# A change to a kernel

A Trainium2 kernel in Tile for eight cores. Each change is traced through the code before it is run; then its result is given, and at the end why.

## The inputs

From the reference program:

~~~python
kernel_name = 'mk_xattn_ffn_d1_seqx_r4_939086'
~~~

The reference program's inputs, by name, type and shape, before any split over the cores:

~~~text
x: bfloat16 [16, 128, 256]
ctx_1024: bfloat16 [16, 128, 256]
L0_xattn_w_q: bfloat16 [256, 256]
L0_xattn_w_kv: bfloat16 [256, 32]
L0_xattn_w_concat: bfloat16 [256, 256]
L0_ffn_attn_nw: bfloat16 [256]
L0_ffn_attn_nb: bfloat16 [256]
L0_ffn_wg: bfloat16 [256, 8]
L0_ffn_inter_w: bfloat16 [8, 256, 1024]
L0_ffn_inter_b: bfloat16 [8, 1024]
L0_ffn_output_w: bfloat16 [8, 1024, 256]
L0_ffn_output_b: bfloat16 [8, 256]
L0_ffn_res_inter_w: bfloat16 [256, 1024]
L0_ffn_res_inter_b: bfloat16 [1024]
L0_ffn_res_output_w: bfloat16 [1024, 256]
L0_ffn_res_output_b: bfloat16 [256]
L0_ffn_res_coef: bfloat16 [256, 2]
~~~

## The kernel

This version passes the check below.

~~~python
import concourse.bass as bass
from concourse import mybir
F32 = mybir.dt.float32
BF = mybir.dt.bfloat16
FP = mybir.dt.float16
U32 = mybir.dt.uint32
AF = mybir.ActivationFunctionType
ALU = mybir.AluOpType
AX = mybir.AxisListType
EIGHT = ("core_a", "core_b", "hbm")
def input_shard_spec():
    return {
        "x": (EIGHT, None, None),
        "ctx_1024": (EIGHT, None, None),
        "L0_ffn_inter_w": (EIGHT, None, None),
        "L0_ffn_inter_b": (EIGHT, None),
        "L0_ffn_output_w": (EIGHT, None, None),
        "L0_ffn_output_b": (EIGHT, None),
    }
def kernel(tc, ins, outs):
    nc = tc.nc
    v, s, g, pe = nc.vector, nc.scalar, nc.gpsimd, nc.tensor
    out = outs[0]
    from contextlib import ExitStack
    y_rows = nc.dram_tensor("y_rows", [2048, 256], FP, kind="Internal")
    with ExitStack() as st:
        cst = st.enter_context(tc.sbuf_pool(name="cst", bufs=1))
        psp = st.enter_context(tc.psum_pool(name="psp", bufs=1))
        st.enter_context(tc.manual_schedule(engines={mybir.EngineType.PE, mybir.EngineType.Activation, mybir.EngineType.DVE, mybir.EngineType.Pool}))
        def ct(shape, dt, name):
            return cst.tile(shape, dt, name=name)
        B = [psp.tile([128, 512], F32, name=f"B{i}")[:] for i in range(8)]
        MM = pe.matmul
        x_sb = ct([128, 2, 256], BF, "x_sb")
        c_sb = ct([128, 2, 256], BF, "c_sb")
        wq_raw = ct([128, 2, 256], BF, "wq_raw")
        wkv = ct([128, 2, 32], BF, "wkv")
        wc = ct([128, 2, 256], BF, "wc")
        gb16 = ct([128, 2, 2], BF, "gb16")
        wgc16 = ct([128, 2, 10], BF, "wgc16")
        rw1 = ct([128, 2, 1024], BF, "rw1")
        rw2 = ct([128, 8, 256], BF, "rw2")
        ew1 = ct([128, 2, 1024], BF, "ew1")
        ew2 = ct([128, 8, 256], BF, "ew2")
        hb2 = ct([128, 128], BF, "hb2")
        hb1 = ct([128, 128], BF, "hb1")
        rb2 = ct([128, 256], BF, "rb2")
        eb2 = ct([128, 256], BF, "eb2")
        nc.sync.dma_start(out=x_sb[:, 0], in_=ins["x"][0])
        s.dma_start(out=c_sb[:], in_=ins["ctx_1024"].rearrange("b p f -> p b f"))
        s.dma_start(out=x_sb[:, 1], in_=ins["x"][1])
        nc.sync.dma_start(out=wkv[:], in_=ins["L0_xattn_w_kv"].rearrange("(k p) f -> p k f", p=128))
        nc.sync.dma_start(out=wq_raw[:], in_=ins["L0_xattn_w_q"].rearrange("(k p) f -> p k f", p=128))
        tc.keep_in_program_order(s.preload_act_table_set("natural_log_exp_and_others"))
        nc.sync.dma_start(out=wc[:], in_=ins["L0_xattn_w_concat"].rearrange("(k p) f -> p k f", p=128))
        nc.sync.dma_start(out=gb16[:, 0, :], in_=ins["L0_ffn_attn_nw"].rearrange("(k p) -> p k", p=128))
        nc.sync.dma_start(out=wgc16[:, :, 0:8], in_=ins["L0_ffn_wg"].rearrange("(k p) f -> p k f", p=128))
        nc.sync.dma_start(out=wgc16[:, :, 8:10], in_=ins["L0_ffn_res_coef"].rearrange("(k p) f -> p k f", p=128))
        nc.sync.dma_start(out=gb16[:, 1, :], in_=ins["L0_ffn_attn_nb"].rearrange("(k p) -> p k", p=128))
        nc.sync.dma_start(out=rw1[:], in_=ins["L0_ffn_res_inter_w"].rearrange("(k p) f -> p k f", p=128))
        for q in range(4):
            nc.sync.dma_start(out=hb1[32 * q : 32 * q + 4, :], in_=ins["L0_ffn_res_inter_b"].rearrange("(a c p) -> a c p", a=2, p=128)[q % 2])
            nc.sync.dma_start(out=hb2[32 * q : 32 * q + 4, :], in_=ins["L0_ffn_inter_b"].rearrange("o (a c p) -> (o a) c p", a=2, p=128)[q % 2])
        nc.sync.dma_start(out=ew1[:], in_=ins["L0_ffn_inter_w"][0].rearrange("(k p) f -> p k f", p=128))
        nc.sync.dma_start(out=ew2[:], in_=ins["L0_ffn_output_w"][0].rearrange("(k p) f -> p k f", p=128))
        nc.sync.dma_start(out=rw2[:], in_=ins["L0_ffn_res_output_w"].rearrange("(k p) f -> p k f", p=128))
        nc.sync.dma_start(out=rb2[:], in_=ins["L0_ffn_res_output_b"].rearrange("(o f) -> o f", o=1).to_broadcast([128, 256]))
        nc.sync.dma_start(out=eb2[:], in_=ins["L0_ffn_output_b"][:, :].to_broadcast([128, 256]))
        idb = ct([128, 128], BF, "idb")
        g.memset(idb[:], 1.0)
        g.affine_select(out=idb[:], in_=idb[:], pattern=[[-1, 128]], compare_op=ALU.is_equal, fill=0.0, base=0, channel_multiplier=1)
        ones_b = ct([128, 256], BF, "ones_b")
        v.memset(ones_b[:], 1.0)
        pid = v.partition_id()
        def warm(n, bank):
            for _ in range(n):
                MM(B[bank][:, 272:512], lhsT=ones_b[:, 0:128], rhs=ones_b[:, 0:240], start=True, stop=True)
        warm(11, 7)
        wqp = ct([128, 2, 16, 32], BF, "wqp")
        wkr = ct([128, 2, 4, 32], BF, "wkr")
        negm = ct([128, 2, 4, 4], FP, "negm")
        vaug = ct([128, 2, 17], FP, "vaug")
        v.memset(wkr[:], 0.0)
        v.memset(wqp[:], 0.0)
        v.memset(vaug[:], 1.0)
        eps = ct([128, 2], F32, "eps")
        v.memset(eps[:, 0:1], 1e-5)
        v.memset(eps[:, 1:2], 1e-17)
        y_my = [ct([128, 256], FP, f"y_my{b}") for b in range(2)]
        y_all = [y_rows[:, :].rearrange("(b r p) f -> b p r f", b=2, p=128)[b] for b in range(2)]
        m_my = ct([128, 16], BF, "m_my")
        m_all = ct([128, 8, 16], BF, "m_all")
        eo_my = [[ct([128, 128], FP, f"eo_my{h}{d}") for d in range(2)] for h in range(2)]
        eo_all = [ct([128, 8, 256], FP, f"eo_all{h}") for h in range(2)]
        o_my = [[ct([128, 128], BF, f"o_my{b}{d}") for d in range(2)] for b in range(2)]
        o_all = [ct([128, 8, 256], BF, f"o_all{b}") for b in range(2)]
        cc = st.enter_context(
            tc.collective(
                replica_groups=[list(range(8))],
                shared_outs=[t[:] for t in (m_all, *eo_all, *o_all)] + y_all,
                sems=11,
            )
        )
        nsem = [0]
        def gather(dst, src):
            sem = cc.sems[nsem[0]]
            nsem[0] += 1
            inc = cc.remote_dma_broadcast_einops(dst, src, remote_sem=sem, repeat="R p f -> S p R f")
            cc.wait_inc(sem, inc, acquire=[dst])
        wt = ct([128, 2, 20], F32, "wt")
        wth = ct([128, 2, 2, 20], FP, "wth")
        wcen = ct([128, 2, 10], F32, "wcen")
        wsp = ct([128, 2, 2, 10], FP, "wsp")
        wwsp = ct([128, 2, 2, 10], FP, "wwsp")
        gb = ct([128, 2, 2], F32, "gb")
        cmb = ct([128, 20], F32, "cmb")
        cmn = ct([128, 10], F32, "cmn")
        gw, nb = gb[:, 0, :], gb[:, 1, :]
        g.tensor_copy(gb[:], gb16[:])
        for i in range(2):
            g.tensor_tensor(wt[:, :, 10 * i : 10 * i + 10], wgc16[:], gb[:, i].unsqueeze(2).to_broadcast([128, 2, 10]), op=ALU.mult)
        g.tensor_copy(wth[:, :, 0], wt[:])
        g.tensor_tensor(wth[:, :, 1], wt[:], wth[:, :, 0], op=ALU.subtract)
        cT = ct([128, 2, 2, 128], BF, "cT")
        bs = ct([128, 2, 6], F32, "bs")
        mv = ct([128, 2, 2], F32, "mv")
        rs = ct([128, 2], F32, "rs")
        xn = ct([128, 2, 256], FP, "xn")
        xnT = ct([128, 2, 2, 128], FP, "xnT")
        qT = ct([128, 2, 512], FP, "qT")
        kT = ct([128, 256], FP, "kT")
        wcT = ct([128, 2, 2, 128], BF, "wcT")
        xrT = ct([128, 2, 2, 128], BF, "xrT")
        for b in range(2):
            for k in range(2):
                MM(B[0][:, 256 * k + 128 * b : 256 * k + 128 * b + 128], lhsT=c_sb[:, b, 128 * k : 128 * k + 128], rhs=idb[:], start=True, stop=True)
        warm(2, 7)
        def moments(b):
            v.bn_stats(bs[:, b], x_sb[:, b])
            v.bn_aggr(mv[:, b], bs[:, b])
        def ln0(b):
            s.activation(rs[:, b : b + 1], mv[:, b, 1:2], AF.Ln, bias=eps[:, 0:1])
        def exp0(b):
            s.activation(rs[:, b : b + 1], rs[:, b : b + 1], AF.Exp, scale=-0.5)
        def normed(b, dst):
            v.tensor_scalar(xn[:, b], x_sb[:, b], mv[:, b, 0:1], rs[:, b : b + 1], op0=ALU.subtract, op1=ALU.mult)
            for k in range(2):
                MM(dst[:, 128 * k : 128 * k + 128], lhsT=xn[:, b, 128 * k : 128 * k + 128], rhs=idb[:], start=True, stop=True)
        def queries(b, dsts):
            for gi in range(4):
                for k in range(2):
                    MM(dsts[gi], lhsT=wqp[:, k, 4 * gi : 4 * gi + 4].rearrange("p a b -> p (a b)"), rhs=xnT[:, b, k], start=k == 0, stop=k == 1)
        def scores(b, js):
            for gi in range(4):
                for j in js:
                    MM(B[j][:, 128 * gi : 128 * gi + 128], lhsT=qT[32 * j : 32 * j + 16, b, 128 * gi : 128 * gi + 128], rhs=kT[32 * j : 32 * j + 16, 128 * b : 128 * b + 128], start=True, stop=True)
        moments(0)
        ln0(0)
        exp0(0)
        v.tensor_copy(wkr[:, :, :, 0:16], wkv[:, :, 0:16].unsqueeze(2).to_broadcast([128, 2, 4, 16]))
        s.copy(cT[:].rearrange("p k b f -> p (k b f)"), B[0])
        normed(0, B[1])
        v.tensor_single_scalar(wqp[:].rearrange("p k h d -> p (k h) d")[:, :, 0:16], wq_raw[:].rearrange("p k (h d) -> p (k h) d", d=16), 0.25, op=ALU.mult)
        moments(1)
        s.copy(xnT[:, 0].rearrange("p k f -> p (k f)"), B[1][:, 0:256])
        for k in range(2):
            MM(B[3][:, 0:256], lhsT=wkr[:, k].rearrange("p a b -> p (a b)"), rhs=cT[:, k].rearrange("p b f -> p (b f)"), start=k == 0, stop=k == 1)
        ln0(1)
        s.copy(kT[:], B[3][:, 0:256])
        exp0(1)
        qp = [B[4 + gi][:, 0:128] for gi in range(4)]
        queries(0, qp)
        vp = B[6][:, 256:288]
        for b in range(2):
            for k in range(2):
                MM(vp[:, 16 * b : 16 * b + 16], lhsT=cT[:, k, b], rhs=wkv[:, k, 16:32], start=k == 0, stop=k == 1)
        for gi in range(4):
            (s.copy, v.tensor_copy)[gi % 2](qT[:, 0, 128 * gi : 128 * gi + 128], qp[gi])
        s.copy(vaug[:, :, 0:16], vp.rearrange("p (b d) -> p b d", b=2))
        scores(0, range(4))
        normed(1, B[7][:, 256:512])
        s.copy(xnT[:, 1].rearrange("p k f -> p (k f)"), B[7][:, 256:512])
        P = ct([128, 2, 4, 512], FP, "P")
        o = ct([128, 2, 16, 16], FP, "o")
        rd = ct([128, 2, 16], F32, "rd")
        oT = ct([128, 2, 2, 128], FP, "oT")
        def maximum(b, j):
            v.tensor_reduce(negm[:, b, j], B[j].rearrange("p (g k) -> p g k", g=4), axis=AX.X, op=ALU.max, negate=True)
        def main(b, j):
            MM(B[4 + j], lhsT=kT[32 * j : 32 * j + 16, 128 * b : 128 * b + 128], rhs=qT[32 * j : 32 * j + 16, b], start=True, stop=False)
        def shift(b, j):
            for gi in range(4):
                MM(B[4 + j][:, 128 * gi : 128 * gi + 128], lhsT=negm[:, b, j, gi : gi + 1].to_broadcast([128, 128]), rhs=idb[:], start=False, stop=gi == 3)
            s.activation(P[:, b, j], B[4 + j], AF.Exp)
        def o3(b):
            return B[b][:, 0:272].rearrange("p (h d) -> p h d", d=17)
        def values(b, js):
            for j in js:
                for gi in range(4):
                    MM(o3(b)[:, 4 * gi + j, :], lhsT=P[:, b, j, 128 * gi : 128 * gi + 128], rhs=vaug[:, b], start=True, stop=True)
        def normalise(b):
            v.reciprocal(rd[:, b], o3(b)[:, :, 16])
            v.tensor_tensor(o[:, b], o3(b)[:, :, 0:16], rd[:, b].unsqueeze(2).to_broadcast([128, 16, 16]), op=ALU.mult)
        x1 = [B[3][:, 0:256], B[6][:, 0:256]]
        raw = [B[4][:, 0:10], B[7][:, 0:10]]
        ops = [B[2][:, 0:256], B[5][:, 0:256]]
        def own_logits(b):
            for k in range(2):
                for i in range(2):
                    MM(raw[b], lhsT=xrT[:, b, k], rhs=wsp[:, k, i], start=k == 0 and i == 0, stop=False)
        def attended(b):
            for k in range(2):
                MM(x1[b], lhsT=oT[:, b, k], rhs=wc[:, k, :], start=False, stop=k == 1)
        def attended_logits(b):
            for k in range(2):
                for i in range(2):
                    MM(raw[b], lhsT=oT[:, b, k], rhs=wwsp[:, k, i], start=False, stop=k == 1 and i == 1)
        def turn_o(b):
            ov = o[:, b].rearrange("p h d -> p (h d)")
            for k in range(2):
                MM(ops[b][:, 128 * k : 128 * k + 128], lhsT=ov[:, 128 * k : 128 * k + 128], rhs=idb[:], start=True, stop=True)
        bs2 = ct([128, 2, 6], F32, "bs2")
        mv2 = ct([128, 2, 2], F32, "mv2")
        s12 = ct([128, 2], F32, "s12")
        s1 = ct([128, 2], F32, "s1")
        L = ct([128, 2, 10], F32, "L")
        mx = ct([128, 2, 8], F32, "mx")
        ix = ct([128, 2, 8], U32, "ix")
        def stats(b):
            v.bn_stats(bs2[:, b], x1[b])
            v.bn_aggr(mv2[:, b], bs2[:, b])
        def inv_std(b):
            s.activation(s12[:, b : b + 1], mv2[:, b, 1:2], AF.Ln, bias=eps[:, 1:2], scale=1.0 + 1e-12)
            s.activation(s12[:, b : b + 1], s12[:, b : b + 1], AF.Exp, scale=-0.5)
        def gate_in(b):
            v.scalar_tensor_tensor(L[:, b], raw[b], s12[:, b : b + 1], cmb[:, 10:20], op0=ALU.mult, op1=ALU.add)
        def gate_max(b):
            v.max(mx[:, b], L[:, b, 0:8])
        def gate_index(b):
            v.max_index(ix[:, b], mx[:, b], L[:, b, 0:8])
        def gate_mask(b):
            v.tensor_tensor(m_my[:, 8 * b : 8 * b + 8], iota8[:], ix[:, b, 0:1].to_broadcast([128, 8]), op=ALU.is_equal)
        cm = ct([128, 2], F32, "cm")
        ms = ct([128, 2], F32, "ms")
        aT = ct([128, 2, 2, 128], BF, "aT")
        yT = [[B[0][:, 0:128], B[1][:, 0:128]], [B[0][:, 128:256], B[0][:, 256:384]]]
        def turned_y(b):
            for k in range(2):
                MM(yT[b][k], lhsT=y_my[b][:, 128 * k : 128 * k + 128], rhs=idb[:], start=True, stop=True)
        def tokens(b):
            v.tensor_scalar(y_my[b][:], x1[b], mv2[:, b, 0:1], s12[:, b : b + 1], op0=ALU.subtract, op1=ALU.mult)
        for j in range(3):
            main(0, j)
        queries(1, [B[7][:, 128 * gi : 128 * gi + 128] for gi in range(4)])
        s.copy(qT[:, 1], B[7])
        maximum(0, 0)
        shift(0, 0)
        tri = ct([128, 128], BF, "tri")
        g.memset(tri[:], 1.0)
        g.affine_select(out=tri[:], in_=tri[:], pattern=[[1, 128]], compare_op=ALU.is_ge, fill=0.0, base=0, channel_multiplier=-1)
        iota8 = ct([128, 8], U32, "iota8")
        g.iota(iota8[:], pattern=[[1, 8]], base=0, channel_multiplier=0)
        iotas = ct([32, 256], FP, "iotas")
        g.iota(iotas[:], pattern=[[1, 256]], base=0, channel_multiplier=0, allow_small_or_imprecise_dtypes=True)
        islot = ct([128, 2], F32, "islot")
        g.iota(islot[:], pattern=[[128, 2]], base=0, channel_multiplier=1, allow_small_or_imprecise_dtypes=True)
        iotak = ct([128, 16], F32, "iotak")
        g.iota(iotak[:], pattern=[[128, 16]], base=1, channel_multiplier=1, allow_small_or_imprecise_dtypes=True)
        steps = ct([32, 132], FP, "steps")
        odd = ct([32, 1], U32, "odd")
        g.iota(odd[:], pattern=[[0, 1]], base=0, channel_multiplier=1)
        below = ct([128, 128], BF, "below")
        g.memset(below[:], 1.0)
        g.affine_select(out=below[:], in_=below[:], pattern=[[-1, 128]], compare_op=ALU.is_gt, fill=0.0, base=0, channel_multiplier=1)
        mine = ct([128, 18], BF, "mine")
        g.memset(mine[:], 0.0)
        cum = ct([128, 17], BF, "cum")
        g.memset(cum[:], 0.0)
        maximum(0, 1)
        shift(0, 1)
        scores(1, (0, 1))
        main(0, 3)
        maximum(0, 2)
        shift(0, 2)
        maximum(0, 3)
        shift(0, 3)
        scores(1, (2, 3))
        main(1, 0)
        main(1, 1)
        maximum(1, 0)
        shift(1, 0)
        maximum(1, 1)
        shift(1, 1)
        main(1, 2)
        main(1, 3)
        maximum(1, 2)
        shift(1, 2)
        def turned_x(b):
            for k in range(2):
                MM(B[4][:, 256 * b + 128 * k : 256 * b + 128 * k + 128], lhsT=x_sb[:, b, 128 * k : 128 * k + 128], rhs=idb[:], start=True, stop=True)
        values(0, range(4))
        maximum(1, 3)
        shift(1, 3)
        v.reciprocal(rd[:, 0], o3(0)[:, :, 16])
        v.tensor_tensor(o[:, 0], o3(0)[:, :, 0:16], rd[:, 0].unsqueeze(2).to_broadcast([128, 16, 16]), op=ALU.mult)
        turned_x(0)
        turned_x(1)
        v.tensor_copy(xrT[:, 0].rearrange("p k f -> p (k f)"), B[4][:, 0:256])
        v.tensor_single_scalar(odd[:], odd[:], 1, op=ALU.bitwise_and)
        MM(x1[0], lhsT=idb[:], rhs=x_sb[:, 0], start=True, stop=False)
        for k in range(2):
            for i in range(2):
                MM(B[2][:, 480:500], lhsT=ones_b[:, 0:128], rhs=wth[:, k, i], start=k == 0 and i == 0, stop=k == 1 and i == 1)
        s.copy(cmb[:], B[2][:, 480:500])
        values(1, (0, 1, 2))
        turn_o(0)
        s.copy(oT[:, 0].rearrange("p k f -> p (k f)"), ops[0])
        g.tensor_scalar(cmn[:], cmb[:, 0:10], -1.0 / 256.0, None, op0=ALU.mult)
        g.tensor_tensor(wcen[:], cmn[:].unsqueeze(1).to_broadcast([128, 2, 10]), wt[:, :, 0:10], op=ALU.add)
        g.tensor_copy(wsp[:, :, 0], wcen[:])
        g.tensor_tensor(wsp[:, :, 1], wcen[:], wsp[:, :, 0], op=ALU.subtract)
        g.tensor_scalar(steps[:, 128:129], odd[:], 1920.0, -896.0, op0=ALU.mult, op1=ALU.add)
        g.affine_select(out=steps[:, 128:129], in_=steps[:, 128:129], pattern=[[0, 1]], compare_op=ALU.not_equal, fill=0.0, base=0, channel_multiplier=1)
        g.affine_select(out=steps[:, 128:129], in_=steps[:, 128:129], pattern=[[0, 1]], compare_op=ALU.not_equal, fill=-1920.0, base=-16, channel_multiplier=1)
        values(1, (3,))
        for kd in range(2):
            for kf in range(2):
                MM(B[5][:, 256 * kf + 128 * kd : 256 * kf + 128 * kd + 128], lhsT=wc[:, kd, 128 * kf : 128 * kf + 128], rhs=idb[:], start=True, stop=True)
        s.copy(wcT[:].rearrange("p a b f -> p (a b f)"), B[5])
        v.reciprocal(rd[:, 1], o3(1)[:, :, 16])
        v.tensor_tensor(o[:, 1], o3(1)[:, :, 0:16], rd[:, 1].unsqueeze(2).to_broadcast([128, 16, 16]), op=ALU.mult)
        v.tensor_copy(xrT[:, 1].rearrange("p k f -> p (k f)"), B[4][:, 256:512])
        MM(x1[1], lhsT=idb[:], rhs=x_sb[:, 1], start=True, stop=False)
        attended(0)
        warm(2, 0)
        turn_o(1)
        s.copy(oT[:, 1].rearrange("p k f -> p (k f)"), ops[1])
        v.bn_stats(bs2[:, 0], x1[0])
        v.bn_aggr(mv2[:, 0], bs2[:, 0])
        inv_std(0)
        nms = ct([128, 2], F32, "nms")
        def normalised(b):
            v.tensor_scalar(nms[:, b : b + 1], mv2[:, b, 0:1], s12[:, b : b + 1], -1.0, op0=ALU.mult, op1=ALU.mult)
            s.activation(y_my[b][:], x1[b], AF.Identity, bias=nms[:, b : b + 1], scale=s12[:, b : b + 1])
        wwps = B[2][:, 480:500].rearrange("p (k f) -> p k f", k=2)
        for kd in range(2):
            for i in range(2):
                for kf in range(2):
                    MM(B[2][:, 480 + 10 * kd : 490 + 10 * kd], lhsT=wcT[:, kf, kd], rhs=wsp[:, kf, i], start=i == 0 and kf == 0, stop=i == 1 and kf == 1)
        v.tensor_copy(wwsp[:, :, 0], wwps)
        v.tensor_tensor(wwsp[:, :, 1], wwps, wwsp[:, :, 0], op=ALU.subtract)
        own_logits(0)
        own_logits(1)
        warm(2, 0)
        attended(1)
        attended_logits(0)
        attended_logits(1)
        normalised(0)
        gather(y_all[0], y_my[0][:])
        warm(7, 0)
        turned_y(0)
        v.bn_stats(bs2[:, 1], x1[1])
        v.bn_aggr(mv2[:, 1], bs2[:, 1])
        gate_in(0)
        s.activation(s12[:, 1:2], mv2[:, 1, 1:2], AF.Ln, bias=eps[:, 1:2], scale=1.0 + 1e-12)
        s.activation(s1[:], mv2[:, :, 1], AF.Ln, bias=eps[:, 0:1])
        s.activation(s12[:, 1:2], s12[:, 1:2], AF.Exp, scale=-0.5)
        s.activation(s1[:], s1[:], AF.Exp, scale=-0.5)
        s.activation(aT[:, 0, 0], B[0][:, 0:128], AF.Identity, bias=nb[:, 0:1], scale=gw[:, 0:1])
        gate_max(0)
        gate_index(0)
        gate_mask(0)
        normalised(1)
        gate_in(1)
        gate_max(1)
        gate_index(1)
        gate_mask(1)
        v.tensor_tensor(cm[:], L[:, :, 8], L[:, :, 9], op=ALU.max)
        d = ct([128, 2, 10], F32, "d")
        v.tensor_tensor(d[:, :, 0:8], L[:, :, 0:8], mx[:, :, 0:1].to_broadcast([128, 2, 8]), op=ALU.subtract)
        v.tensor_tensor(d[:, :, 8:10], L[:, :, 8:10], cm[:].unsqueeze(2).to_broadcast([128, 2, 2]), op=ALU.subtract)
        v.tensor_scalar(aT[:, 0, 1], B[1][:, 0:128], gw[:, 1:2], nb[:, 1:2], op0=ALU.mult, op1=ALU.add)
        gather(m_all[:], m_my[:])
        gather(y_all[1], y_my[1][:])
        s.activation(d[:], d[:], AF.Exp)
        tc.keep_in_program_order(s.preload_act_table_set("gelu_apprx_tanh_and_others"))
        for b in range(2):
            g.tensor_scalar(ms[:, b : b + 1], mv2[:, b, 0:1], s1[:, b : b + 1], -1.0, op0=ALU.mult, op1=ALU.mult)
        g.tensor_scalar(s1[:], s1[:], 1.0, None, op0=ALU.add)
        ge = ct([128, 2], F32, "ge")
        g.tensor_scalar(ge[:], ix[:, :, 0], 256.0, None, op0=ALU.mult)
        hr = [ct([128, 8, 128], BF, f"hr{b}") for b in range(2)]
        he = [ct([128, 8, 128], BF, f"he{b}") for b in range(2)]
        cs = ct([128, 2, 2], F32, "cs")
        w0 = ct([128, 2], F32, "w0")
        w1 = ct([128, 2], F32, "w1")
        base = ct([128, 2, 256], F32, "base")
        def hidden_bias(hb, banks):
            for q in range(4):
                MM(B[banks[q]], lhsT=hb[32 * q : 32 * q + 4, :], rhs=idb[32 * q : 32 * q + 4, 32 * q : 32 * q + 4].unsqueeze(2).to_broadcast([4, 4, 128]), start=True, stop=False)
        def hidden(wt1, x, banks, h, a, gelu=True):
            for k in range(2):
                for q in range(4):
                    ic = 4 * a + q
                    MM(B[banks[a]][:, 128 * q : 128 * q + 128], lhsT=wt1[:, k, 128 * ic : 128 * ic + 128], rhs=x(k), start=False, stop=q == 3 and k == 1)
            if gelu:
                activated(banks, h, a)
        def activated(banks, h, a):
            s.activation(h[:, 4 * a : 4 * a + 4].rearrange("p c f -> p (c f)"), B[banks[a]], AF.Gelu_apprx_tanh)
        def second(dst, wt2, h, ics):
            for ic in ics:
                MM(dst, lhsT=h[:, ic], rhs=wt2[:, ic, :], start=ic == 0, stop=ic == 7)
        warm(4, 3)
        hidden_bias(hb1, (2, 4, 5, 7))
        warm(4, 3)
        turned_y(1)
        warm(2, 3)
        hidden(rw1, lambda k: aT[:, 0, k], (2, 4), hr[0], 0, gelu=False)
        for k in range(2):
            v.tensor_scalar(aT[:, 1, k], yT[1][k], gw[:, k : k + 1], nb[:, k : k + 1], op0=ALU.mult, op1=ALU.add)
        mf = m_all[:].rearrange("p r f -> p (r f)")
        after = ct([32, 256], FP, "after")
        first = B[3][0:17, 256:257]
        le = [ct([128, 128], FP, f"le{h}") for h in range(2)]
        row = [ct([128, 1], F32, f"row{h}") for h in range(2)]
        idx = [ct([128, 1], U32, f"idx{h}") for h in range(2)]
        yg = [ct([128, 256], FP, f"yg{h}") for h in range(2)]
        own = m_all[:].rearrange("p r (b e) -> p (r b) e", e=8)[:, :, bass.ds(pid, 1)].rearrange("p c o -> p (c o)")
        v.tensor_copy(mine[:, 1:17], own)
        v.tensor_tensor_scan(cum[:, 1:17], ones_b[:, 0:16], own, 0.0, op0=ALU.mult, op1=ALU.add)
        MM(B[1][0:17, 0:128], lhsT=mine[:, 1:18], rhs=tri[:], start=True, stop=False)
        MM(B[1][0:17, 0:128], lhsT=mine[:, 0:17], rhs=below[:], start=False, stop=True)
        MM(first, lhsT=cum[:], rhs=ones_b[:, 0:1], start=True, stop=True)
        s.copy(steps[0:17, 0:128], B[1][0:17, 0:128])
        activated((2, 4), hr[0], 0)
        v.tensor_scalar(after[0:17], iotas[0:17], first, None, op0=ALU.is_ge)
        for b in range(2):
            s.activation(base[:, b], x1[b], AF.Identity, bias=ms[:, b : b + 1], scale=s1[:, b : b + 1])
        def slots(cs_):
            for c in cs_:
                MM(B[0][:, 8 * c + 8 : 128], lhsT=ones_b[:, 0:128], rhs=mf[:, 8 * c : 8 * c + 8].unsqueeze(1).to_broadcast([128, 15 - c, 8]), start=False, stop=c == 14)
        MM(B[0][:, 0:128], lhsT=tri[:], rhs=mf, start=True, stop=False)
        slots(range(8))
        gp = [B[1][:, 129:258], B[1][:, 258:387]]
        for h in range(2):
            MM(gp[h], lhsT=after[0:17, 128 * h : 128 * h + 128], rhs=steps[0:17, 0:129], start=True, stop=True)
        slots(range(8, 15))
        locs = ct([128, 16, 8], F32, "locs")
        s.copy(locs[:].rearrange("p c e -> p (c e)"), B[0][:, 0:128])
        hidden(rw1, lambda k: aT[:, 0, k], (2, 4), hr[0], 1)
        hidden(rw1, lambda k: aT[:, 1, k], (5, 7), hr[1], 0)
        hidden(rw1, lambda k: aT[:, 1, k], (5, 7), hr[1], 1)
        v.tensor_reduce(cs[:, :, 0], d[:, :, 0:8], axis=AX.X, op=ALU.add)
        v.tensor_reduce(cs[:, :, 1], d[:, :, 8:10], axis=AX.X, op=ALU.add)
        for h in range(2):
            v.tensor_scalar(le[h][:], gp[h][:, 0:128], islot[:, h : h + 1], None, op0=ALU.is_le, op1=ALU.add, accum_out=row[h][:])
            if h == 0:
                v.reciprocal(cs[:], cs[:])
            v.tensor_tensor(idx[h][:], row[h][:], gp[h][:, 128:129], op=ALU.add)
            g.indirect_dma_start(yg[h][:], None, y_rows[:, :], bass.IndirectOffsetOnAxis(ap=idx[h][:], axis=0))
        dT = [ct([128, 2, 128], BF, f"dT{h}") for h in range(2)]
        dps = [[B[1 + k][:, 128 * h : 128 * h + 128] for k in range(2)] for h in range(2)]
        eops = [B[1][:, 0:256], B[2][:, 0:256]]
        rps = [B[4][:, 0:256], B[4][:, 256:512]]
        second(rps[0], rw2, hr[0], range(4))
        gj = ct([128, 2, 8], F32, "gj")
        gs = ct([128, 2], F32, "gs")
        ga = ct([128, 2], F32, "ga")
        kept = ct([128, 2], F32, "kept")
        dg = ct([128, 2, 128], FP, "dg")
        gbc = ct([128, 256], FP, "gbc")
        for b in range(2):
            v.scalar_tensor_tensor(gj[:, b], locs[:, bass.ds(2 * pid + b, 1), :].rearrange("p o e -> p (o e)"), 1.0, m_my[:, 8 * b : 8 * b + 8], op0=ALU.mult, op1=ALU.mult, accum_out=gs[:, b : b + 1])
        v.tensor_tensor(w0[:], d[:, :, 8], cs[:, :, 1], op=ALU.mult)
        v.tensor_tensor(w1[:], d[:, :, 9], cs[:, :, 1], op=ALU.mult)
        v.tensor_tensor(ga[:], gs[:], ge[:], op=ALU.add)
        v.tensor_scalar(kept[:], gs[:], 257.0, None, op0=ALU.is_lt)
        v.tensor_tensor(w1[:], w1[:], cs[:, :, 0], op=ALU.mult)
        for b in range(2):
            v.tensor_scalar(dg[:, b], idb[:], ga[:, b : b + 1], kept[:, b : b + 1], op0=ALU.mult, op1=ALU.mult)
        MM(B[0][:, 256:512], lhsT=ones_b[:, 0:128], rhs=dg[:].rearrange("p b f -> p (b f)"), start=True, stop=True)
        v.tensor_copy(gbc[:], B[0][:, 256:512])
        second(rps[0], rw2, hr[0], range(4, 8))
        hidden_bias(hb2, (3, 6, 5, 7))
        cw = [ct([128, 256], FP, f"cw{k}") for k in range(16)]
        def weights(ks):
            for k in ks:
                v.tensor_scalar(cw[k][:], gbc[:], iotak[:, k : k + 1], None, op0=ALU.is_equal)
        weights(range(0, 6, 2))
        def dispatched(h):
            for k in range(2):
                MM(dps[h][k], lhsT=yg[h][:, 128 * k : 128 * k + 128], rhs=idb[:], start=True, stop=True)
            if h == 0:
                s.activation(dT[h][:, 0, :], dps[h][0], AF.Identity, bias=nb[:, 0:1], scale=gw[:, 0:1])
            for k in range(1 - h, 2):
                v.tensor_scalar(dT[h][:, k, :], dps[h][k], gw[:, k : k + 1], nb[:, k : k + 1], op0=ALU.mult, op1=ALU.add)
        eps_ = [[B[0][:, 0:128], B[1][:, 256:384]], [B[2][:, 256:384], B[0][:, 128:256]]]
        def expert_out(h, ics):
            for dd in range(2):
                for ic in ics:
                    MM(eps_[h][dd], lhsT=he[h][:, ic], rhs=ew2[:, ic, 128 * dd : 128 * dd + 128], start=ic == 0, stop=ic == 7)
        def send_expert(h):
            for dd in range(2):
                dc = slice(128 * dd, 128 * dd + 128)
                v.tensor_tensor(eo_my[h][dd][:], eps_[h][dd], eb2[:, dc], op=ALU.add)
                gather(eo_all[h][:, :, dc], eo_my[h][dd][:])
        dispatched(0)
        second(rps[1], rw2, hr[1], range(5))
        weights((6,))
        hidden(ew1, lambda k: dT[0][:, k], (3, 6), he[0], 0)
        dispatched(1)
        hidden(ew1, lambda k: dT[0][:, k], (3, 6), he[0], 1)
        weights(range(8, 12, 2))
        second(rps[1], rw2, hr[1], range(5, 6))
        expert_out(0, range(4))
        expert_out(0, range(4, 8))
        send_expert(0)
        weights(range(12, 16, 2))
        for a in range(2):
            hidden(ew1, lambda k: dT[1][:, k], (5, 7), he[1], a)
        second(rps[1], rw2, hr[1], range(6, 8))
        for b in range(2):
            v.scalar_tensor_tensor(base[:, b], rb2[:], w0[:, b : b + 1], base[:, b], op0=ALU.mult, op1=ALU.add)
        for b in range(2):
            v.scalar_tensor_tensor(base[:, b], rps[b], w0[:, b : b + 1], base[:, b], op0=ALU.mult, op1=ALU.add)
        expert_out(1, range(4))
        expert_out(1, range(4, 8))
        send_expert(1)
        weights(range(1, 16, 2))
        o4 = out.rearrange("(r b) p f -> b p r f", b=2)
        cps = [[B[3][:, 0:128], B[6][:, 0:128]], [B[5][:, 0:128], B[7][:, 0:128]]]
        def combine(b, dd, h):
            for e in range(8):
                MM(cps[b][dd], lhsT=cw[2 * e + h][:, 128 * b : 128 * b + 128], rhs=eo_all[h][:, e, 128 * dd : 128 * dd + 128], start=h == 0 and e == 0, stop=h == 1 and e == 7)
        for dd in range(2):
            for b in range(2):
                combine(b, dd, 0)
        for b in range(2):
            for dd in range(2):
                dc = slice(128 * dd, 128 * dd + 128)
                combine(b, dd, 1)
                v.scalar_tensor_tensor(o_my[b][dd][:], cps[b][dd], w1[:, b : b + 1], base[:, b, dc], op0=ALU.mult, op1=ALU.add)
                gather(o_all[b][:, :, dc], o_my[b][dd][:])
            nc.sync.dma_start(out=o4[b], in_=o_all[b][:])
~~~

## The check

Each version is built for the chip and then run in the instruction-level simulator with its race detector on. The run must end, and the outputs must be finite and agree with the reference within bounds. A version can fail by a data race, a semaphore race, a deadlock, NaN or inf, wrong values, a read of memory that it has not written, or a refusal by the build. The simulator fills memory that was never written with NaN and refuses most reads of bytes that still belong to an earlier tile. Tile gives a tile its slot at its first write; tiles of one tag take their slots in the order in which the code first writes them, while other ready work may be reordered; a deadlock over slots is found when the kernel is built.

## Change 1, to the kernel above

~~~diff
--- before.py
+++ after.py
@@ -319,6 +319,7 @@
         g.tensor_tensor(wcen[:], cmn[:].unsqueeze(1).to_broadcast([128, 2, 10]), wt[:, :, 0:10], op=ALU.add)
         g.tensor_copy(wsp[:, :, 0], wcen[:])
         g.tensor_tensor(wsp[:, :, 1], wcen[:], wsp[:, :, 0], op=ALU.subtract)
+        g.tensor_copy(xrT[:, 1].rearrange("p k f -> p (k f)"), B[4][:, 256:512])
         g.tensor_scalar(steps[:, 128:129], odd[:], 1920.0, -896.0, op0=ALU.mult, op1=ALU.add)
         g.affine_select(out=steps[:, 128:129], in_=steps[:, 128:129], pattern=[[0, 1]], compare_op=ALU.not_equal, fill=0.0, base=0, channel_multiplier=1)
         g.affine_select(out=steps[:, 128:129], in_=steps[:, 128:129], pattern=[[0, 1]], compare_op=ALU.not_equal, fill=-1920.0, base=-16, channel_multiplier=1)
@@ -329,7 +330,6 @@
         s.copy(wcT[:].rearrange("p a b f -> p (a b f)"), B[5])
         v.reciprocal(rd[:, 1], o3(1)[:, :, 16])
         v.tensor_tensor(o[:, 1], o3(1)[:, :, 0:16], rd[:, 1].unsqueeze(2).to_broadcast([128, 16, 16]), op=ALU.mult)
-        v.tensor_copy(xrT[:, 1].rearrange("p k f -> p (k f)"), B[4][:, 256:512])
         MM(x1[1], lhsT=idb[:], rhs=x_sb[:, 1], start=True, stop=False)
         attended(0)
         warm(2, 0)
~~~

### Trace

1. Hunk one adds `g.tensor_copy(xrT[:, 1].rearrange("p k f -> p (k f)"), B[4][:, 256:512])` after the `wsp[:, :, 1]` subtract. It touches SBUF `xrT[:, 1]` (128 x 256 BF) and PSUM bank 4, columns 256 to 511, on the Pool queue. Hunk two removes the `v.tensor_copy` with the same destination and source, which stood after the multiply into `o[:, 1]`. No semaphore, pool tag, shape or index changes.

2. Operand memory. `B = [psp.tile([128, 512], F32, name=f"B{i}")[:] for i in range(8)]`, with `psp = st.enter_context(tc.psum_pool(name="psp", bufs=1))`. So `B[4]` is a PSUM tile: 512 fp32 is 2048 bytes, one whole bank. The new source is the second half of that bank, bytes 1024 to 2047 of each partition. The destination is `ct([128, 2, 2, 128], BF, "xrT")` from the SBUF pool.

3. Engine. `v, s, g, pe = nc.vector, nc.scalar, nc.gpsimd, nc.tensor`, so `g` is the GpSimd engine. Question: may `g` read PSUM here? The Trainium skill's page "PSUM — Partial Sum Buffer" lists GpSimdE as neither reading nor writing PSUM, and says any GpSimd operation with a PSUM operand fails the back end's verifier. The instruction is a plain `g.tensor_copy`, not `nc.any`, so no scheduler is free to move it to another engine; moreover Pool is listed in `manual_schedule`. The operand stays on GpSimd and is not legal.

4. Whether the passing code already has a PSUM operand on `g` would weaken step 3. The Pool instructions around it: `g.tensor_scalar(cmn[:], cmb[:, 0:10], ...)` reads `cmb`, an SBUF tile filled by `s.copy(cmb[:], B[2][:, 480:500])`. `g.tensor_tensor(wcen[:], ...)` reads `cmn` and `wt`, both SBUF. `g.tensor_copy(wsp[:, :, 0], wcen[:])` is SBUF to SBUF. The later `ms`, `s1` and `ge` operations read `mv2`, `s1` and `ix`, all `ct` tiles. `g.indirect_dma_start` moves DRAM rows into `yg`. The detour of `cmb` through `s.copy` matches the rule: none of these takes a `B[...]` operand. The new line is the only one.

5. Data availability, aside from legality. `turned_x(1)` runs k = 0 and k = 1: `B[4][:, 256:384]` and `B[4][:, 384:512]`, both with start and stop. It is issued before `v.tensor_copy(xrT[:, 0]..., B[4][:, 0:256])`, hence in program order ahead of the new line. The bytes exist under that name before the read. The first reader of `xrT[:, 1]` is `own_logits(1)`, MM with `lhsT=xrT[:, b, k]`, after both the old and the new position. Nothing stale is read.

6. Later writers of bank 4: `raw[0]` is `B[4][:, 0:10]`, first written by `own_logits(0)` with start=True, after `s.copy(wcT...)`. It would wait on the earlier read through the dependency tracking that Tile applies. `hidden_bias(hb1, (2, 4, 5, 7))` comes later still. No unordered pair is apparent by order alone.

7. Neighbours on the Pool queue. Before the new line stands the `wsp[:, :, 1]` subtract, after it `steps[:, 128:129]` from `odd`. The new copy shares no bytes with either. On the Vector queue, removal leaves the `o[:, 1]` multiply followed by `v.bn_stats(bs2[:, 0], x1[0])`; `turn_o(1)` still reads `o[:, 1]`, whose writer stays. A cycle does not arise: the copy depends on `turned_x(1)`, issued before it, and Pool's `wcen` chain depends on `cmb`, also earlier.

8. Dtype and shape of the new copy: fp32 in, BF out, 256 elements on each side, `xrT[:, 1]` being 2 x 128. These agree with the removed copy, so the sole objection is memory reach. The write is to SBUF, so PSUM's 4-byte write rule is not involved.

9. Ranking. Ordering, coverage and shapes all survive the move. The engine's lack of a PSUM port is fixed when the instruction is built, is independent of schedule, and is met before any simulation step. The forecast is a refusal by the build at the added `g.tensor_copy`, because its source is `B[4][:, 256:512]`.

Verdict before the run: the build refuses it (chance of passing: 2 in 100).

### Result

The version was refused by the build.

~~~text
ValueError: I-446 (InstTensorCopy): ins[0], tensor 'B4_106', is in PSUM, which the Pool engine (nc.gpsimd) cannot read or write, and the compiler refuses it. Issue this instruction on nc.vector or nc.scalar, or give it a tensor in SBUF
~~~

## Trying a fix

Step 3 found this fault: the message's `ins[0]`, tensor `B4_106`, is `B[4][:, 256:512]` in PSUM, and I-446 is the added `g.tensor_copy`. The repair needs a reader with a PSUM port; `s.copy` keeps the early place and still relieves Vector.

~~~diff
--- before.py
+++ after.py
@@ -320,5 +320,5 @@
         g.tensor_copy(wsp[:, :, 0], wcen[:])
         g.tensor_tensor(wsp[:, :, 1], wcen[:], wsp[:, :, 0], op=ALU.subtract)
-        g.tensor_copy(xrT[:, 1].rearrange("p k f -> p (k f)"), B[4][:, 256:512])
+        s.copy(xrT[:, 1].rearrange("p k f -> p (k f)"), B[4][:, 256:512])
         g.tensor_scalar(steps[:, 128:129], odd[:], 1920.0, -896.0, op0=ALU.mult, op1=ALU.add)
         g.affine_select(out=steps[:, 128:129], in_=steps[:, 128:129], pattern=[[0, 1]], compare_op=ALU.not_equal, fill=0.0, base=0, channel_multiplier=1)
~~~

ScalarE may read PSUM, and the copy keeps its shape, fp32 source and BF destination. It stands after both matmuls of `turned_x(1)` and before `own_logits(1)`, so nothing it waits for comes later. The new risk is bank 4, which Vector also reads for `xrT[:, 0]` and `own_logits(0)` later overwrites; the tracking of accesses to one bank should order both. That risk is small, and no space is added. Chance of passing: 96 in 100.

The patched version passed the check.

The pass confirms that the copy may stand at the early place when ScalarE makes it; the patched version was not run on a chip. The patch cures the fault. It keeps the earlier place and the relief of the Vector queue, and gives up the use of Pool. Another place to mend is the same `s.copy` after the `wcT` copy, still ahead of `own_logits(1)`, though no printed run tests it.

## Why change 1 failed

GpSimd has no access to PSUM, whatever the order or the data. The message states the rule, and the Trainium skill's PSUM page agrees. The destination, a `ct` tile in SBUF, was legal; the source alone was refused. Before the change the same copy was a `v.tensor_copy`, on an engine that may read PSUM.

On a chip. The build refuses this version, so no program exists and nothing reaches a chip.

The trace in hindsight. Step 3 decided it and holds. The result settles that the builder itself refuses the operand. Step 6 leaned on the dependency tracking for the later write of `raw[0]` into bank 4; for the Pool copy that order was not run, and with the copy on ScalarE at the same place the patched version passed. Step 6 named no second fault.

To carry over. When a compute instruction is moved to `nc.gpsimd`, check that no tensor operand, source or destination, is in PSUM; an operand taken from a `psum_pool` tile is refused by the build.
